# A change to a kernel

A Trainium2 kernel in raw Bass. Each change is traced through the code before it is run; then its result is given, and at the end why.

## The inputs

From the reference program:

~~~python
kernel_name = 'mk_adj_preln_d1_adj_256_28811c'
_drawn_inputs = setup_inputs
def setup_inputs(seed: int = 0):
    np.random.seed(seed)
    _w = jnp.asarray
    def _rec_inputs():
        import jax
        import jax.numpy as jnp
        _gk = jax.random.key(seed)
        x = -0.0005207 + 1.001 * jax.random.normal(jax.random.fold_in(_gk, 1), (8192, 256), jnp.float32)
        _w = (1.0 + jnp.arange(8192, dtype=jnp.float32)) ** -0.5
        _w = _w / _w.mean()
        _pij = jnp.clip(0.000488281 * _w[:, None] * _w[None, :], 0.0, 1.0)
        _a = jax.random.uniform(jax.random.fold_in(_gk, 2), (8192, 8192)) < _pij
        adj = _a.astype(jnp.int32)
        return x, adj
    x, adj = _rec_inputs()
    def _L0_gnn_setup():
        import jax, jax.numpy as jnp
        import numpy as np
        N, IN_DIM, OUT_DIM = (8192, 256, 256)
        NEG_INF = -1000000000.0
        key = jax.random.key(seed)
        k1, k2, k3, k4 = jax.random.split(key, 4)
        X = jax.random.normal(k1, (N, IN_DIM), dtype=jnp.float32)
        A = jax.random.randint(k2, (N, N), 0, 2).astype(jnp.int32)
        W_fc = jax.random.normal(k3, (IN_DIM, OUT_DIM), dtype=jnp.float32) * (1.0 / np.sqrt(IN_DIM))
        b_fc = jnp.zeros((OUT_DIM,), dtype=jnp.float32)
        w_att = jax.random.normal(k4, (2 * OUT_DIM,), dtype=jnp.float32) * (1.0 / np.sqrt(2 * OUT_DIM))
        b_att = jnp.zeros((), dtype=jnp.float32)
        return {'X': X, 'A': A, 'W_fc': W_fc, 'b_fc': b_fc, 'w_att': w_att, 'b_att': b_att}
    _L0_gnn_all = _L0_gnn_setup()
    _L0_gnn_in = {k: v for k, v in _L0_gnn_all.items() if k in ('W_fc', 'b_fc', 'w_att', 'b_att', )}
    del _L0_gnn_all
    return {
        "x": x,
        "adj": adj,
        "L0_gnn_W_fc": _L0_gnn_in["W_fc"],
        "L0_gnn_b_fc": _L0_gnn_in["b_fc"],
        "L0_gnn_w_att": _L0_gnn_in["w_att"],
        "L0_gnn_b_att": _L0_gnn_in["b_att"],
    }
def setup_inputs(seed=0):
    import zlib
    import numpy as np
    out = dict(_drawn_inputs(seed))
    spreads = {'L0_gnn_b_fc': (0.0, 0.1)}
    factors = {}
    for name, (base, spread) in spreads.items():
        noise = np.random.default_rng([zlib.crc32(name.encode()), seed]).standard_normal(out[name].shape)
        drawn = base * np.exp(spread * noise) if base else spread * noise
        out[name] = jnp.asarray(drawn.astype(out[name].dtype))
    for name, factor in factors.items():
        out[name] = (out[name] * factor).astype(out[name].dtype)
    return out
~~~

## The kernel

This version passes the check below.

~~~python
from contextlib import ExitStack
import concourse.bass as bass
from concourse import mybir
ALU = mybir.AluOpType
ACT = mybir.ActivationFunctionType
AX = mybir.AxisListType
F32, F16, I32 = mybir.dt.float32, mybir.dt.float16, mybir.dt.int32
P = 128
N = 8192
D = 256
NT = N // P
KH = D // P
LN_EPS = 1e-5
NV = D + 1
NE = D + 2
GT = 4
NG = NT // GT
DC = GT // 2
Q = 4
QP = P // Q
F = P // QP
CW = N // Q
CWORDS = CW // 2
PAIRS = NT // 2
HALVES = 2
RAW = 2 * F
UNROLL = 8
PIECES = [(t, t + 4) for t in range(0, NT - 8, 4)] + [(NT - 8, NT)]
SHIFT = 4
TOP = 32768.0
TINY = 1e-20
RSTD_STEPS = 5
EPI_STEPS = 5
NEG_INF = -1e9
MAX_SPREAD = 6.0
MAX_DEPTH = 1e8
MIN_G, MAX_G = 1e-12, 1e15
GEN_STEPS = 7
def build(nc, x, adj, w_fc, b_fc, w_att, b_att, scratch, out):
    with ExitStack() as ctx:
        def sb(name, shape, dt=F32):
            return ctx.enter_context(nc.sbuf_tensor(name, shape, dt))
        def sem(name):
            return ctx.enter_context(nc.semaphore(name))
        g_mem = sb("g_mem", [P, SHIFT + NT, NE])
        raw = sb("raw", [P, RAW, CW], I32)
        mask = sb("mask", [P, F, CW], F16)
        turned = sb("turned", [P, 2, CWORDS // QP, F, QP], I32)
        stats = sb("stats", [P, GT, 6])
        mean_var = sb("mean_var", [P, 2, GT, 2])
        neg_mean = sb("neg_mean", [P, 2, GT - DC])
        std = sb("std", [P, 2, GT])
        rstd = sb("rstd", [P, 2, GT])
        var_eps = sb("var_eps", [P, GT])
        newton = sb("newton", [P, GT])
        y_t = sb("y_t", [P, 2, D])
        w_ext = sb("w_ext", [P, KH, NE])
        wa_b = sb("wa_b", [P, 2 * D])
        b_all = sb("b_all", [P, D])
        g_part = sb("g_part", [P, GT, D])
        ident = sb("ident", [P, P])
        ones_n = sb("ones_n", [P, P])
        eps = sb("eps", [P, 1])
        w_norm_sq = sb("w_norm_sq", [P, 1])
        w_norm = sb("w_norm", [P, 1])
        g_bound = sb("g_bound", [P, 1])
        inv_bound = sb("inv_bound", [P, 1])
        e_scale = sb("e_scale", [P, 1])
        extremes = sb("extremes", [P, 3])
        least = sb("least", [P, 2])
        extremes_all = sb("extremes_all", [P, 3])
        shift_terms = sb("shift_terms", [P, 3])
        row_shift = sb("row_shift", [P, 1])
        checks = sb("checks", [P, 4])
        direct = sb("direct", [P, 1], I32)
        neg_m = sb("neg_m", [P, 1])
        e = sb("e", [P, NT])
        es = sb("es", [P, NT])
        den = sb("den", [P, 1])
        rden = sb("rden", [P, 1])
        lonely = sb("lonely", [P, 1])
        scaled = sb("scaled", [P, NV])
        x_in_odd = sb("x_in_odd", [P, GT, D])
        late = sb("late", [P, 2 * GT, D])
        g_ext = g_mem[:, SHIFT:]
        parts = g_mem[:].rearrange("p t c -> p (t c)").bitcast(F16).rearrange("p (t h c) -> p t h c", h=2, c=NE)
        words = mask[:].rearrange("p f c -> p (f c)").bitcast(I32).rearrange("p (f a t) -> p f t a", f=F, a=QP)
        at = turned[:].rearrange("p h t f b -> p (h t f b)").bitcast(F16).rearrange("p (h t m r) -> p h t m r", h=2, m=P, r=2)
        x_in_even = g_mem[:, 0:SHIFT].rearrange("p t c -> p (t c)")[:, 0:GT * D].rearrange("p (n d) -> p n d", n=GT)
        x_in = [x_in_even, x_in_odd]
        y = late[:].rearrange("p (k n) d -> p k n d", k=2)
        x_res, y_out = late[:, 0:2], late[:, 2:4]
        shifted = late[:, 4]
        base = late[:, 5]
        g_sum, g_mean = late[:, 6], late[:, 7]
        w_work = raw[:, F + 2].bitcast(F32).rearrange("p (j k d) -> p j k d", j=4, k=KH)
        w_prod, w_sq = w_work[:, 0:2], w_work[:, 2]
        gen_adj = raw[:, 0:F].rearrange("p f c -> p (f c)")
        gen_edge = gen_adj.bitcast(F32)
        gen_scores = raw[:, F:RAW].rearrange("p f c -> p (f c)").bitcast(F32)
        gen_blocks = gen_scores.rearrange("p (a t) -> p t a", t=NT)
        gen_s_dst = turned[:].rearrange("p h t f b -> p (h t f b)").bitcast(F32)
        gen_turned = y_t[:, :, 0:P]
        row_max, neg_row_max = den, lonely
        acc = ctx.enter_context(nc.psum_tensor("acc", [P, 2, 512], F32))
        turn_acc = ctx.enter_context(nc.psum_tensor("turn_acc", [P, 2, 512], F32))
        g_acc = ctx.enter_context(nc.psum_tensor("g_acc", [P, GT, 512], F32))
        weights_in = sem("weights_in")
        x_in_s = [sem(f"x_in_{k}") for k in range(2)]
        raw_in = [sem(f"raw_in_{k}") for k in range(RAW // 2)]
        x_res_in = [sem(f"x_res_in_{k}") for k in range(2)]
        stored = [sem(f"stored_{k}") for k in range(2)]
        ident_ready = sem("ident_ready")
        consts = sem("consts")
        w_ready = sem("w_ready")
        w_sq_ready = sem("w_sq_ready")
        norms_psum = sem("norms_psum")
        norm_max = sem("norm_max")
        norm_root = sem("norm_root")
        bound_step = sem("bound_step")
        stats_done = sem("stats_done")
        var_ready = sem("var_ready")
        std_ready = sem("std_ready")
        rstd_step = sem("rstd_step")
        neg_mean_ready = sem("neg_mean_ready")
        y_dve = sem("y_dve")
        y_act = sem("y_act")
        yt_psum = sem("yt_psum")
        yt_ready = sem("yt_ready")
        g_psum = sem("g_psum")
        g_ready = sem("g_ready")
        part_sum = sem("part_sum")
        g_sum_ready = sem("g_sum_ready")
        g_mean_psum = sem("g_mean_psum")
        g_mean_ready = sem("g_mean_ready")
        s_max_ready = sem("s_max_ready")
        m_ready = sem("m_ready")
        neg_m_ready = sem("neg_m_ready")
        e_ready = sem("e_ready")
        es_ready = sem("es_ready")
        hi_ready = sem("hi_ready")
        lo_dve = sem("lo_dve")
        scaled_ready = sem("scaled_ready")
        lo_pool = sem("lo_pool")
        masked = sem("masked")
        transposed = sem("transposed")
        summed = sem("summed")
        epi_step = sem("epi_step")
        out_ready = sem("out_ready")
        shift_step = sem("shift_step")
        check_step = sem("check_step")
        gen_setup = sem("gen_setup")
        gen_scratch = sem("gen_scratch")
        gen_s_dst_in = sem("gen_s_dst_in")
        gen_adj_in = sem("gen_adj_in")
        gen_x_in = sem("gen_x_in")
        gen_step = sem("gen_step")
        gen_exp = sem("gen_exp")
        gen_turn_psum = sem("gen_turn_psum")
        gen_turn_ready = sem("gen_turn_ready")
        gen_product = sem("gen_product")
        gen_rest = sem("gen_rest")
        gen_out = sem("gen_out")
        gen_stored = sem("gen_stored")
        x_groups = x.rearrange("(p g n) d -> g p n d", p=P, n=GT)
        x_tiles = x.rearrange("(i p) d -> i p d", p=P)
        out_tiles = out.rearrange("(i p) d -> i p d", p=P)
        adj_quarters = adj.rearrange("(i f b) (q c) -> i q b f c", f=F, b=QP, q=Q)
        adj_rows = adj.rearrange("(p t) j -> t p j", t=NT)
        x_rows = x.rearrange("(p t) d -> t p d", t=NT)
        out_rows = out.rearrange("(p t) d -> t p d", t=NT)
        def load_adjacency(eng, i, slot, half, quadrants):
            for q in quadrants:
                eng.dma_start(raw[q * QP:(q + 1) * QP, slot:slot + 2],
                              adj_quarters[i, q, :, 2 * half:2 * half + 2]).then_inc(raw_in[slot // 2], 16)
        def wait(eng, s, count):
            if not isinstance(count, int) or count > 0:
                eng.wait_ge(s, count)
        def is_direct(eng):
            eng.wait_ge(check_step, 6)
            return eng.value_load(direct[0:1, 0:1], min_val=0, max_val=1)
        block = ctx.enter_context(nc.Block())
        @block.sync
        def _(sp):
            sp.dma_start(x_in[0], x_groups[0]).then_inc(x_in_s[0], 16)
            sp.dma_start(w_ext[:, :, 0:D], w_fc.rearrange("(k p) d -> p k d", p=P)).then_inc(weights_in, 16)
            sp.dma_start(wa_b[:], w_att.partition_broadcast(P)).then_inc(weights_in, 16)
            sp.dma_start(b_all[:], b_fc.partition_broadcast(P)).then_inc(weights_in, 16)
            sp.dma_start(shift_terms[:, 0:1], b_att.partition_broadcast(P)).then_inc(weights_in, 16)
            def load_x(w, slots=(0, 1)):
                for k in slots:
                    wait(sp, y_dve, DC * (2 * w + k - 1))
                    wait(sp, y_act, (GT - DC) * (2 * w + k - 1))
                    sp.dma_start(x_in[k][:], x_groups[2 * w + k]).then_inc(x_in_s[k], 16)
            def load_tile(u, parity, halves=range(HALVES)):
                for half in halves:
                    wait(sp, masked, F * (2 * u + parity - 2) + 2 * half + 2)
                    load_adjacency(sp, 2 * u + parity, F * parity + 2 * half, half, (0, 2))
            load_x(0, slots=(1,))
            load_adjacency(sp, 0, 0, 0, (0, 2))
            load_x(1)
            load_adjacency(sp, 0, 2, 1, (0, 2))
            load_x(2)
            load_adjacency(sp, 1, 4, 0, (0, 2))
            sp.wait_ge(shift_step, 2)
            sp.wait_ge(norms_psum, 1)
            load_adjacency(sp, 1, 6, 1, (0, 2))
            load_x(3)
            load_tile(1, 0, halves=(0,))
            load_x(4)
            load_tile(1, 0, halves=(1,))
            with sp.Fori(5, NG // 2) as w:
                load_x(w)
            def store(i, slot):
                sp.wait_ge(out_ready, i + 1)
                sp.dma_start(out_tiles[i], y_out[:, slot]).then_inc(stored[slot], 16)
            def load_residual(i, slot):
                wait(sp, out_ready, i - 1)
                sp.dma_start(x_res[:, slot], x_tiles[i]).then_inc(x_res_in[slot], 16)
            load_tile(1, 1)
            def direct_rows():
                for parity in range(2):
                    load_residual(parity, parity)
                with sp.Fori(2, PAIRS) as u:
                    for parity in range(2):
                        load_tile(u, parity)
                        store(2 * u + parity - 4, parity)
                        load_residual(2 * u + parity - 2, parity)
                for i in range(NT - 4, NT):
                    store(i, i % 2)
                    if i + 2 < NT:
                        load_residual(i + 2, i % 2)
                for slot in range(2):
                    sp.wait_ge(stored[slot], 16 * (NT // 2))
            def general_rows():
                sp.wait_ge(gen_setup, 1)
                sp.dma_start(scratch.rearrange("(p t) -> p t", t=NT), es[:]).then_inc(gen_scratch, 16)
                sp.wait_ge(gen_scratch, 16)
                sp.wait_ge(transposed, 2 * F)
                sp.dma_start(gen_s_dst, scratch.partition_broadcast(P)).then_inc(gen_s_dst_in, 16)
                for slot in range(RAW // 2):
                    sp.wait_ge(raw_in[slot], 16 * Q * 2)
                def row_tile(w):
                    wait(sp, gen_step, GEN_STEPS * (w - 1) + 4)
                    sp.dma_start(gen_adj, adj_rows[w]).then_inc(gen_adj_in, 16)
                    wait(sp, gen_out, w)
                    sp.dma_start(x_res[:, 0], x_rows[w]).then_inc(gen_x_in, 16)
                    sp.wait_ge(gen_out, w + 1)
                    sp.dma_start(out_rows[w], y_out[:, 0]).then_inc(gen_stored, 16)
                row_tile(0)
                with sp.Fori(1, NT) as w:
                    row_tile(w)
                sp.wait_ge(gen_stored, 16 * NT)
            with sp.If(is_direct(sp) > 0):
                direct_rows()
            with sp.Else():
                general_rows()
        @block.gpsimd
        def _(pool):
            nc.gpsimd.memset(ident[:], 0.0).then_inc(ident_ready, 1)
            pool.wait_ge(ident_ready, 1)
            nc.gpsimd.affine_select(out=ident[:], in_=ident[:], compare_op=ALU.not_equal, fill=1.0, base=0,
                                    pattern=[[-1, P]], channel_multiplier=1).then_inc(ident_ready, 1)
            pool.wait_ge(g_ready, GT)
            nc.gpsimd.tensor_copy(g_part[:], g_ext[:, 0:GT, 0:D]).then_inc(part_sum, 1)
            def add_group(g):
                pool.wait_ge(g_ready, GT * (g + 1))
                pool.wait_ge(part_sum, g)
                nc.gpsimd.tensor_tensor(g_part[:], g_part[:], g_ext[:, bass.ds(g * GT, GT), 0:D], ALU.add).then_inc(part_sum, 1)
            with pool.Fori(1, NG - 1) as g:
                add_group(g)
            pool.wait_ge(s_max_ready, 3)
            nc.gpsimd.partition_all_reduce(extremes_all[:], extremes[:], P, bass.bass_isa.ReduceOp.max).then_inc(m_ready, 1)
            add_group(NG - 1)
            def direct_low_parts():
                def low_part(g):
                    t = 4 * g + 3
                    pool.wait_ge(hi_ready, t + 1)
                    nc.gpsimd.tensor_tensor(scaled[:], g_ext[:, t, 0:NV], es[:, bass.ds(t, 1)].to_broadcast([P, NV]), ALU.mult).then_inc(scaled_ready, 1)
                    pool.wait_ge(scaled_ready, g + 1)
                    nc.gpsimd.tensor_tensor(parts[:, t, 1, 0:NV], scaled[:], parts[:, t, 0, 0:NV], ALU.subtract).then_inc(lo_pool, 1)
                with pool.Fori(0, NT // 8) as w:
                    for half in range(2):
                        low_part(2 * w + half)
            with pool.If(is_direct(pool) > 0):
                direct_low_parts()
        @block.tensor
        def _(pe):
            pe.wait_ge(w_sq_ready, 1)
            pe.wait_ge(consts, 2)
            for k in range(KH):
                mm = nc.tensor.matmul(g_acc[:, 0, 0:D], ones_n[:], w_sq[:, k], start=(k == 0), stop=(k == KH - 1))
            mm.then_inc(norms_psum, 1)
            pe.wait_ge(norm_max, 1)
            pe.wait_ge(ident_ready, 2)
            pe.wait_ge(w_ready, 1)
            def turn(w, m):
                t = 2 * GT * w + m
                g, n = 2 * w + m // GT, m % GT
                if n < DC:
                    pe.wait_ge(y_dve, DC * g + n + 1)
                else:
                    pe.wait_ge(y_act, (GT - DC) * g + n - DC + 1)
                wait(pe, yt_ready, t - 1)
                for k in range(KH):
                    mm = nc.tensor.transpose(turn_acc[:, m % 2, k * P:(k + 1) * P],
                                             y[:, m // GT % 2, m % GT, k * P:(k + 1) * P], ident[:])
                mm.then_inc(yt_psum, 1)
            def times_w(w, m):
                t = 2 * GT * w + m
                pe.wait_ge(yt_ready, t + 1)
                wait(pe, g_ready, t - GT + 1)
                for k in range(KH):
                    mm = nc.tensor.matmul(g_acc[:, m % GT, 0:NE], y_t[:, m % 2, k * P:(k + 1) * P], w_ext[:, k],
                                          start=(k == 0), stop=(k == KH - 1))
                mm.then_inc(g_psum, 1)
            def two_groups(w, last=False):
                for m in range(2 * GT):
                    if not (last and m == 2 * GT - 1):
                        turn(w, m + 1)
                    times_w(w, m)
            turn(0, 0)
            two_groups(0)
            with pe.Fori(1, NG // 2 - 1) as w:
                two_groups(w)
            two_groups(NG // 2 - 1, last=True)
            def product(parity, t, part):
                return nc.tensor.matmul(acc[:, parity, 0:NV], at[:, parity, t // 2, :, t % 2], parts[:, t, part, 0:NV],
                                        start=(t == 0 and part == 0), stop=(t == NT - 1 and part == 1))
            def direct_products():
                pe.wait_ge(transposed, 2 * F)
                for first, end in PIECES:
                    pe.wait_ge(lo_dve, 3 * end // 4)
                    pe.wait_ge(lo_pool, end // 4)
                    for parity in range(2):
                        for t in range(first, end):
                            for part in range(2):
                                mm = product(parity, t, part)
                        if end == NT:
                            mm.then_inc(summed, 1)
                    if end == NT // 2:
                        pe.wait_ge(g_sum_ready, 1)
                        nc.tensor.matmul(g_acc[:, 0, 0:D], ones_n[:], g_sum, start=True, stop=True).then_inc(g_mean_psum, 1)
                with pe.Fori(1, PAIRS) as u:
                    for parity in range(2):
                        i = 2 * u + parity
                        pe.wait_ge(transposed, F * (i + 1))
                        pe.wait_ge(out_ready, i - 1)
                        for t in range(NT):
                            for part in range(2):
                                mm = product(parity, t, part)
                        mm.then_inc(summed, 1)
            def general_products():
                pe.wait_ge(g_ready, NT)
                pe.wait_ge(gen_setup, 3)
                def row_tile(w):
                    pe.wait_ge(gen_exp, w + 1)
                    wait(pe, gen_out, w)
                    for t in range(NT + 1):
                        if t < NT:
                            wait(pe, gen_turn_ready, NT * w + t - 1)
                            nc.tensor.transpose(turn_acc[:, t % 2, 0:P], gen_blocks[:, t], ident[:]).then_inc(gen_turn_psum, 1)
                        if t > 0:
                            pe.wait_ge(gen_turn_ready, NT * w + t)
                            nc.tensor.matmul(acc[:, 0, 0:NV], gen_turned[:, (t - 1) % 2], g_ext[:, t - 1, 0:NV],
                                             start=(t == 1), stop=(t == NT)).then_inc(gen_product, 1)
                row_tile(0)
                with pe.Fori(1, NT) as w:
                    row_tile(w)
            with pe.If(is_direct(pe) > 0):
                direct_products()
            with pe.Else():
                general_products()
        @block.scalar
        def _(act):
            for i, half in ((0, 0), (0, 1), (1, 0)):
                load_adjacency(act, i, F * i + 2 * half, half, (1, 3))
            act.wait_ge(consts, 2)
            def deviation(w, k):
                g = 2 * w + k
                act.wait_ge(var_ready, GT * (g + 1))
                wait(act, rstd_step, RSTD_STEPS * (g - 1))
                nc.scalar.activation(std[:, k], mean_var[:, k, :, 1], ACT.Sqrt, bias=eps[:, 0:1]).then_inc(std_ready, 1)
            def centre(w, k, n):
                g = 2 * w + k
                act.wait_ge(neg_mean_ready, g + 1)
                wait(act, yt_psum, GT * (g - 1))
                nc.scalar.activation(y[:, k, n], x_in[k][:, n], ACT.Relu, bias=neg_mean[:, k, n - DC:n - DC + 1]).then_inc(y_act, 1)
            def turned_y(t, slot):
                act.wait_ge(yt_psum, t + 1)
                wait(act, g_psum, t - 1)
                nc.scalar.activation(y_t[:, slot], turn_acc[:, slot, 0:D], ACT.Copy).then_inc(yt_ready, 1)
            def scaled_g(g, k, n):
                act.wait_ge(g_psum, GT * g + n + 1)
                act.wait_ge(rstd_step, RSTD_STEPS * (g + 1))
                nc.scalar.activation(g_ext[:, GT * g + n], g_acc[:, n, 0:NE], ACT.Copy, scale=rstd[:, k, n:n + 1]).then_inc(g_ready, 1)
            def group(w, k, last=False):
                g = 2 * w + k
                deviation(w, k)
                if last:
                    act.preload_act_table(ACT.Exp)
                for n in range(DC, GT):
                    centre(w, k, n)
                for n in range(GT):
                    turned_y(GT * g + n, n % 2)
                    if not isinstance(g, int) or g > 0:
                        scaled_g(g - 1, 1 - k, n)
            group(0, 0)
            act.wait_ge(norm_max, 1)
            nc.scalar.activation(w_norm[:], w_norm_sq[:], ACT.Sqrt, scale=float(D * N)).then_inc(norm_root, 1)
            act.wait_ge(shift_step, 2)
            load_adjacency(act, 1, 6, 1, (1, 3))
            group(0, 1)
            def load_ahead(parity, half):
                act.wait_ge(masked, F * parity + 2 * half + 2)
                load_adjacency(act, 2 + parity, F * parity + 2 * half, half, (1, 3))
            with act.Fori(1, 3) as w:
                for k in range(2):
                    group(w, k)
            for half in range(HALVES):
                for k in range(2):
                    group(3 + half, k)
                load_ahead(0, half)
            with act.Fori(5, NG // 2 - 1) as w:
                for k in range(2):
                    group(w, k)
            group(NG // 2 - 1, 0)
            group(NG // 2 - 1, 1, last=True)
            for n in range(GT):
                scaled_g(NG - 1, 1, n)
            act.wait_ge(neg_m_ready, 1)
            nc.scalar.activation(e[:], g_ext[:, :, D], ACT.Exp, bias=neg_m[:, 0:1]).then_inc(e_ready, 1)
            for half in range(HALVES):
                load_ahead(1, half)
            def high_part(w, n):
                t = UNROLL * w + n
                before = UNROLL // 4 * w + n // 4 - 1
                if n % 4 < 3:
                    wait(act, lo_dve, 3 * before + n % 4 + 1)
                else:
                    wait(act, lo_pool, before + 1)
                nc.scalar.activation(parts[:, t, 0, 0:NV], g_ext[:, t, 0:NV], ACT.Copy, scale=es[:, bass.ds(t, 1)]).then_inc(hi_ready, 1)
            def direct_parts():
                act.wait_ge(es_ready, 2)
                for n in range(UNROLL):
                    high_part(0, n)
                with act.Fori(1, NT // UNROLL - 1) as w:
                    for n in range(UNROLL):
                        high_part(w, n)
                act.wait_ge(part_sum, NG)
                for n in range(UNROLL):
                    high_part(NT // UNROLL - 1, n)
                with act.Fori(2, PAIRS) as u:
                    for parity in range(2):
                        for half in range(HALVES):
                            act.wait_ge(masked, F * (2 * u + parity - 2) + 2 * half + 2)
                            load_adjacency(act, 2 * u + parity, F * parity + 2 * half, half, (1, 3))
            def general_exponentials():
                def row_tile(w):
                    act.wait_ge(gen_step, GEN_STEPS * w + 6)
                    nc.scalar.activation(gen_scores, gen_scores, ACT.Exp, bias=neg_row_max[:, 0:1]).then_inc(gen_exp, 1)
                    for t in range(NT):
                        act.wait_ge(gen_turn_psum, NT * w + t + 1)
                        wait(act, gen_product, NT * w + t - 1)
                        nc.scalar.activation(gen_turned[:, t % 2], turn_acc[:, t % 2, 0:P], ACT.Copy).then_inc(gen_turn_ready, 1)
                row_tile(0)
                with act.Fori(1, NT) as w:
                    row_tile(w)
            with act.If(is_direct(act) > 0):
                direct_parts()
            with act.Else():
                general_exponentials()
        @block.vector
        def _(dve):
            nc.vector.memset(ones_n[:], 1.0 / N).then_inc(consts, 1)
            nc.vector.memset(eps[:], LN_EPS).then_inc(consts, 1)
            def statistics(g, k, n):
                nc.vector.bn_stats(stats[:, n], x_in[k][:, n]).then_inc(stats_done, 1)
            def aggregate(k, n):
                nc.vector.bn_aggr(mean_var[:, k, n], stats[:, n]).then_inc(var_ready, 1)
            def centre(k, n):
                nc.vector.tensor_scalar(y[:, k, n], x_in[k][:, n], mean_var[:, k, n, 0:1], 0.0,
                                        ALU.subtract, ALU.max).then_inc(y_dve, 1)
            def newton_step(g, k, step):
                if step == 0:
                    dve.wait_ge(std_ready, g + 1)
                    wait(dve, g_ready, GT * (g - 1))
                    nc.vector.reciprocal(rstd[:, k], std[:, k]).then_inc(rstd_step, 1)
                if step == 1:
                    dve.wait_ge(rstd_step, RSTD_STEPS * g + 1)
                    nc.vector.tensor_tensor(newton[:], rstd[:, k], rstd[:, k], ALU.mult).then_inc(rstd_step, 1)
                    nc.vector.tensor_scalar(var_eps[:], mean_var[:, k, :, 1], LN_EPS, None, ALU.add).then_inc(rstd_step, 1)
                if step == 2:
                    dve.wait_ge(rstd_step, RSTD_STEPS * g + 3)
                    nc.vector.scalar_tensor_tensor(newton[:], newton[:], -0.5, var_eps[:], ALU.mult, ALU.mult).then_inc(rstd_step, 1)
                if step == 3:
                    dve.wait_ge(rstd_step, RSTD_STEPS * g + 4)
                    nc.vector.scalar_tensor_tensor(rstd[:, k], newton[:], 1.5, rstd[:, k], ALU.add, ALU.mult).then_inc(rstd_step, 1)
            def group(w, k):
                g = 2 * w + k
                dve.wait_ge(x_in_s[k], 16 * (w + 1))
                before = not isinstance(g, int) or g > 0
                for n in range(GT + 1):
                    if n < GT:
                        statistics(g, k, n)
                        if before:
                            newton_step(g - 1, 1 - k, n)
                    if n > 0:
                        dve.wait_ge(stats_done, GT * g + n)
                        aggregate(k, n - 1)
                dve.wait_ge(var_ready, GT * (g + 1))
                wait(dve, y_act, (GT - DC) * (g - 1))
                nc.vector.tensor_scalar(neg_mean[:, k], mean_var[:, k, DC:GT, 0], -1.0, None, ALU.mult).then_inc(neg_mean_ready, 1)
                wait(dve, yt_psum, GT * (g - 1))
                for n in range(DC):
                    centre(k, n)
            def weights():
                dve.wait_ge(weights_in, 64)
                nc.vector.tensor_tensor(w_sq, w_ext[:, :, 0:D], w_ext[:, :, 0:D], ALU.mult).then_inc(w_sq_ready, 1)
                for j, half in ((0, 1), (1, 0)):
                    for k in range(KH):
                        last = nc.vector.tensor_tensor_reduce(out=w_prod[:, j, k], in0=w_ext[:, k, 0:D],
                                                              in1=wa_b[:, half * D:(half + 1) * D],
                                                              scale=1.0, scalar=0.0, op0=ALU.mult, op1=ALU.add,
                                                              accum_out=w_ext[:, k, D + j:D + j + 1])
                last.then_inc(w_ready, 1)
            def shift():
                dve.wait_ge(w_ready, 1)
                for j in range(2):
                    nc.vector.tensor_tensor_reduce(out=w_prod[:, j, 0], in0=b_all[:], in1=wa_b[:, j * D:(j + 1) * D],
                                                   scale=1.0, scalar=0.0, op0=ALU.mult, op1=ALU.add,
                                                   accum_out=shift_terms[:, 1 + j:2 + j]).then_inc(shift_step, 1)
                dve.wait_ge(shift_step, 2)
                nc.vector.tensor_reduce(row_shift[:], shift_terms[:], AX.X, ALU.add).then_inc(shift_step, 1)
            def bound():
                dve.wait_ge(norms_psum, 1)
                nc.vector.tensor_reduce(w_norm_sq[:], g_acc[:, 0, 0:D], AX.X, ALU.max).then_inc(norm_max, 1)
                dve.wait_ge(norm_root, 1)
                nc.vector.tensor_scalar(g_bound[:], w_norm[:], TINY, None, ALU.max).then_inc(bound_step, 1)
                dve.wait_ge(bound_step, 1)
                nc.vector.reciprocal(inv_bound[:], g_bound[:]).then_inc(bound_step, 1)
                dve.wait_ge(bound_step, 2)
                nc.vector.tensor_scalar(e_scale[:], inv_bound[:], TOP, None, ALU.mult).then_inc(bound_step, 1)
            def make_mask(i, f, slot, use):
                dve.wait_ge(raw_in[slot // 2], 16 * Q * use)
                wait(dve, transposed, F * (i - 1) + f + 1)
                nc.vector.tensor_scalar(mask[:, f], raw[:, slot], 0.0, None, ALU.is_gt).then_inc(masked, 1)
            def transpose_mask(i, parity, f):
                dve.wait_ge(masked, F * i + f + 1)
                wait(dve, summed, i - 1)
                nc.vector.transpose(turned[:, parity, :, f], words[:, f]).then_inc(transposed, 1)
            def first_masks(j):
                i, f = j // (2 * F), j % F
                if j // F % 2 == 0:
                    make_mask(i, f, F * i + f, 1)
                else:
                    transpose_mask(i, i, f)
            group(0, 0)
            weights()
            shift()
            dve.wait_ge(ident_ready, 2)
            bound()
            group(0, 1)
            for j in range(2, NG):
                group(j // 2, j % 2)
                first_masks(j - 2)
            for step in range(GT):
                newton_step(NG - 1, 1, step)
            for j in range(NG - 2, 4 * F):
                first_masks(j)
            dve.wait_ge(g_ready, NT)
            nc.vector.tensor_reduce(extremes[:, 0:1], g_ext[:, :, D], AX.X, ALU.max).then_inc(s_max_ready, 1)
            nc.vector.tensor_reduce(least[:], g_ext[:, :, D:NE].rearrange("p t c -> p c t"), AX.X, ALU.min).then_inc(s_max_ready, 1)
            dve.wait_ge(s_max_ready, 2)
            nc.vector.tensor_scalar(extremes[:, 1:3], least[:], -1.0, None, ALU.mult).then_inc(s_max_ready, 1)
            dve.wait_ge(m_ready, 1)
            nc.vector.tensor_scalar(neg_m[:], extremes_all[:, 0:1], -1.0, None, ALU.mult).then_inc(neg_m_ready, 1)
            spread, depth = checks[:, 0:1], checks[:, 1:2]
            nc.vector.tensor_scalar(spread, extremes_all[:, 0:1], extremes_all[:, 1:2], MAX_SPREAD, ALU.add, ALU.is_le).then_inc(check_step, 1)
            dve.wait_ge(shift_step, 3)
            nc.vector.scalar_tensor_tensor(depth, extremes_all[:, 1:2], extremes_all[:, 2:3], row_shift[:],
                                           ALU.add, ALU.subtract).then_inc(check_step, 1)
            dve.wait_ge(check_step, 2)
            nc.vector.tensor_scalar(depth, depth, MAX_DEPTH, None, ALU.is_le).then_inc(check_step, 1)
            dve.wait_ge(bound_step, 3)
            nc.vector.tensor_scalar(checks[:, 2:3], g_bound[:], MIN_G, None, ALU.is_ge).then_inc(check_step, 1)
            nc.vector.tensor_scalar(checks[:, 3:4], g_bound[:], MAX_G, None, ALU.is_le).then_inc(check_step, 1)
            dve.wait_ge(check_step, 5)
            nc.vector.tensor_reduce(direct[:], checks[:], AX.X, ALU.min).then_inc(check_step, 1)
            def low_part(t):
                dve.wait_ge(hi_ready, t + 1)
                nc.vector.scalar_tensor_tensor(parts[:, t, 1, 0:NV], g_ext[:, t, 0:NV], es[:, bass.ds(t, 1)], parts[:, t, 0, 0:NV],
                                               ALU.mult, ALU.subtract).then_inc(lo_dve, 1)
            def epilogue(u, parity):
                i = 2 * u + parity
                dve.wait_ge(x_res_in[parity], 16 * (u + 1))
                nc.vector.tensor_tensor(shifted, x_res[:, parity], b_all[:], ALU.add).then_inc(epi_step, 1)
                dve.wait_ge(summed, i + 1)
                nc.vector.tensor_scalar(lonely[:], acc[:, parity, D:NV], 0.0, None, ALU.is_equal).then_inc(epi_step, 1)
                nc.vector.tensor_scalar(den[:], acc[:, parity, D:NV], TINY, inv_bound[:, 0:1], ALU.max, ALU.mult).then_inc(epi_step, 1)
                dve.wait_ge(epi_step, EPI_STEPS * i + 3)
                nc.vector.reciprocal(rden[:], den[:]).then_inc(epi_step, 1)
                nc.vector.scalar_tensor_tensor(base, g_mean, lonely[:, 0:1], shifted, ALU.mult, ALU.add).then_inc(epi_step, 1)
                dve.wait_ge(epi_step, EPI_STEPS * i + 5)
                wait(dve, stored[parity], 16 * u)
                nc.vector.scalar_tensor_tensor(y_out[:, parity], acc[:, parity, 0:D], rden[:, 0:1], base,
                                               ALU.mult, ALU.add).then_inc(out_ready, 1)
            def pair(u):
                for parity in range(2):
                    i = 2 * u + parity
                    for f in range(F):
                        make_mask(i, f, F * parity + f, u + 1)
                    epilogue(u - 1, parity)
                    for f in range(F):
                        transpose_mask(i, parity, f)
            def direct_rows():
                dve.wait_ge(e_ready, 1)
                nc.vector.tensor_scalar(es[:], e[:], e_scale[:, 0:1], None, ALU.mult).then_inc(es_ready, 1)
                nc.vector.tensor_scalar(g_ext[:, :, D], e[:], 0.0, g_bound[:, 0:1], ALU.mult, ALU.add).then_inc(es_ready, 1)
                dve.wait_ge(es_ready, 2)
                for f in range(F):
                    with dve.Fori(f * NT // UNROLL // F, (f + 1) * NT // UNROLL // F) as w:
                        for n in range(UNROLL):
                            if n % 4 < 3:
                                low_part(UNROLL * w + n)
                    if f == 0:
                        dve.wait_ge(part_sum, NG)
                        nc.vector.tensor_reduce(g_sum, g_part[:].rearrange("p n d -> p d n"), AX.X, ALU.add).then_inc(g_sum_ready, 1)
                    make_mask(2, f, f, 2)
                dve.wait_ge(g_mean_psum, 1)
                nc.vector.tensor_copy(g_mean, g_acc[:, 0, 0:D]).then_inc(g_mean_ready, 1)
                for f in range(F):
                    transpose_mask(2, 0, f)
                epilogue(0, 0)
                for f in range(F):
                    make_mask(3, f, F + f, 2)
                epilogue(0, 1)
                for f in range(F):
                    transpose_mask(3, 1, f)
                with dve.Fori(2, PAIRS) as u:
                    pair(u)
                for parity in range(2):
                    epilogue(PAIRS - 1, parity)
            def general_rows():
                dve.wait_ge(e_ready, 1)
                nc.vector.tensor_copy(es[:], g_ext[:, :, D]).then_inc(gen_setup, 1)
                nc.vector.tensor_scalar(e[:], g_ext[:, :, D + 1], row_shift[:, 0:1], None, ALU.add).then_inc(gen_setup, 1)
                dve.wait_ge(gen_setup, 2)
                nc.vector.memset(g_ext[:, :, D], 1.0).then_inc(gen_setup, 1)
                dve.wait_ge(gen_s_dst_in, 16)
                def row_tile(w):
                    dve.wait_ge(gen_adj_in, 16 * (w + 1))
                    nc.vector.tensor_scalar(gen_edge, gen_adj, 0.0, None, ALU.is_gt).then_inc(gen_step, 1)
                    dve.wait_ge(gen_step, GEN_STEPS * w + 1)
                    wait(dve, gen_product, NT * w)
                    nc.vector.scalar_tensor_tensor(gen_scores, gen_s_dst, e[:, bass.ds(w, 1)], gen_edge,
                                                   ALU.add, ALU.mult).then_inc(gen_step, 1)
                    dve.wait_ge(gen_step, GEN_STEPS * w + 2)
                    nc.vector.tensor_scalar(gen_edge, gen_edge, 1.0, -NEG_INF, ALU.subtract, ALU.mult).then_inc(gen_step, 1)
                    dve.wait_ge(gen_step, GEN_STEPS * w + 3)
                    nc.vector.tensor_tensor(gen_scores, gen_scores, gen_edge, ALU.add).then_inc(gen_step, 1)
                    dve.wait_ge(gen_step, GEN_STEPS * w + 4)
                    nc.vector.tensor_reduce(row_max[:], gen_scores, AX.X, ALU.max).then_inc(gen_step, 1)
                    dve.wait_ge(gen_step, GEN_STEPS * w + 5)
                    nc.vector.tensor_scalar(neg_row_max[:], row_max[:], -1.0, None, ALU.mult).then_inc(gen_step, 1)
                    dve.wait_ge(gen_x_in, 16 * (w + 1))
                    nc.vector.tensor_tensor(shifted, x_res[:, 0], b_all[:], ALU.add).then_inc(gen_step, 1)
                    dve.wait_ge(gen_product, NT * (w + 1))
                    nc.vector.reciprocal(rden[:], acc[:, 0, D:NV]).then_inc(gen_rest, 1)
                    dve.wait_ge(gen_rest, w + 1)
                    dve.wait_ge(gen_step, GEN_STEPS * (w + 1))
                    wait(dve, gen_stored, 16 * w)
                    nc.vector.scalar_tensor_tensor(y_out[:, 0], acc[:, 0, 0:D], rden[:, 0:1], shifted,
                                                   ALU.mult, ALU.add).then_inc(gen_out, 1)
                row_tile(0)
                with dve.Fori(1, NT) as w:
                    row_tile(w)
            with dve.If(is_direct(dve) > 0):
                direct_rows()
            with dve.Else():
                general_rows()
_INS = ["x", "adj", "L0_gnn_W_fc", "L0_gnn_b_fc", "L0_gnn_w_att", "L0_gnn_b_att"]
def kernel(**inputs):
    import numpy as np
    import concourse.bacc as bacc
    from concourse.bass_utils import run_bass_kernel_spmd
    nc = bacc.Bacc("TRN2", target_bir_lowering=False, num_devices=1)
    arrays, args = {}, []
    for name in _INS:
        a = np.ascontiguousarray(inputs[name])
        if a.ndim == 0:
            a = a.reshape(1)
        arrays[name] = a
        args.append(nc.dram_tensor(name, a.shape, mybir.dt.from_np(a.dtype), kind="ExternalInput").ap())
    args.append(nc.dram_tensor("scratch", (N,), F32, kind="Internal").ap())
    args.append(nc.dram_tensor("out", (N, D), F32, kind="ExternalOutput").ap())
    build(nc, *args)
    r = run_bass_kernel_spmd(nc, [arrays], core_ids=[0])
    return r.results[0]["out"]
~~~

## The check

Each version is built for the chip and then run in the instruction-level simulator with its race detector on. The run must end, and the outputs must be finite and agree with the reference within bounds. A version can fail by a data race, a semaphore race, a deadlock, NaN or inf, wrong values, a read of memory that it has not written, or a refusal by the build. The simulator fills memory that was never written with NaN and refuses most reads of bytes that still belong to an earlier tile.

## Change 1, to the kernel above

~~~diff
--- before.py
+++ after.py
@@ -25,8 +25,10 @@
 HALVES = 2
 RAW = 2 * F
 UNROLL = 8
+POOL_PART = 2
+DVE_PARTS = [0, 1, 3]
 PIECES = [(t, t + 4) for t in range(0, NT - 8, 4)] + [(NT - 8, NT)]
-SHIFT = 4
+SHIFT = 8
 TOP = 32768.0
 TINY = 1e-20
 RSTD_STEPS = 5
@@ -80,14 +82,13 @@
         rden = sb("rden", [P, 1])
         lonely = sb("lonely", [P, 1])
         scaled = sb("scaled", [P, NV])
-        x_in_odd = sb("x_in_odd", [P, GT, D])
         late = sb("late", [P, 2 * GT, D])
         g_ext = g_mem[:, SHIFT:]
         parts = g_mem[:].rearrange("p t c -> p (t c)").bitcast(F16).rearrange("p (t h c) -> p t h c", h=2, c=NE)
         words = mask[:].rearrange("p f c -> p (f c)").bitcast(I32).rearrange("p (f a t) -> p f t a", f=F, a=QP)
         at = turned[:].rearrange("p h t f b -> p (h t f b)").bitcast(F16).rearrange("p (h t m r) -> p h t m r", h=2, m=P, r=2)
-        x_in_even = g_mem[:, 0:SHIFT].rearrange("p t c -> p (t c)")[:, 0:GT * D].rearrange("p (n d) -> p n d", n=GT)
-        x_in = [x_in_even, x_in_odd]
+        x_in = [g_mem[:, GT * k:GT * (k + 1)].rearrange("p t c -> p (t c)")[:, 0:GT * D].rearrange("p (n d) -> p n d", n=GT)
+                for k in range(2)]
         y = late[:].rearrange("p (k n) d -> p k n d", k=2)
         x_res, y_out = late[:, 0:2], late[:, 2:4]
         shifted = late[:, 4]
@@ -274,7 +275,7 @@
             add_group(NG - 1)
             def direct_low_parts():
                 def low_part(g):
-                    t = 4 * g + 3
+                    t = 4 * g + POOL_PART
                     pool.wait_ge(hi_ready, t + 1)
                     nc.gpsimd.tensor_tensor(scaled[:], g_ext[:, t, 0:NV], es[:, bass.ds(t, 1)].to_broadcast([P, NV]), ALU.mult).then_inc(scaled_ready, 1)
                     pool.wait_ge(scaled_ready, g + 1)
@@ -394,17 +395,21 @@
                 act.wait_ge(g_psum, GT * g + n + 1)
                 act.wait_ge(rstd_step, RSTD_STEPS * (g + 1))
                 nc.scalar.activation(g_ext[:, GT * g + n], g_acc[:, n, 0:NE], ACT.Copy, scale=rstd[:, k, n:n + 1]).then_inc(g_ready, 1)
-            def group(w, k, last=False):
-                g = 2 * w + k
+            def prepare(w, k, last=False):
                 deviation(w, k)
                 if last:
                     act.preload_act_table(ACT.Exp)
                 for n in range(DC, GT):
                     centre(w, k, n)
+            def group(w, k, end=None):
+                g = 2 * w + k
                 for n in range(GT):
                     turned_y(GT * g + n, n % 2)
                     if not isinstance(g, int) or g > 0:
                         scaled_g(g - 1, 1 - k, n)
+                    if n == 1 and end != "last":
+                        prepare(w + k, 1 - k, last=(end == "next to last"))
+            prepare(0, 0)
             group(0, 0)
             act.wait_ge(norm_max, 1)
             nc.scalar.activation(w_norm[:], w_norm_sq[:], ACT.Sqrt, scale=float(D * N)).then_inc(norm_root, 1)
@@ -424,8 +429,8 @@
             with act.Fori(5, NG // 2 - 1) as w:
                 for k in range(2):
                     group(w, k)
-            group(NG // 2 - 1, 0)
-            group(NG // 2 - 1, 1, last=True)
+            group(NG // 2 - 1, 0, end="next to last")
+            group(NG // 2 - 1, 1, end="last")
             for n in range(GT):
                 scaled_g(NG - 1, 1, n)
             act.wait_ge(neg_m_ready, 1)
@@ -434,11 +439,11 @@
                 load_ahead(1, half)
             def high_part(w, n):
                 t = UNROLL * w + n
-                before = UNROLL // 4 * w + n // 4 - 1
-                if n % 4 < 3:
-                    wait(act, lo_dve, 3 * before + n % 4 + 1)
+                before = UNROLL // 4 * w + (n - SHIFT) // 4
+                if n % 4 == POOL_PART:
+                    wait(act, lo_pool, before + 1)
                 else:
-                    wait(act, lo_pool, before + 1)
+                    wait(act, lo_dve, 3 * before + DVE_PARTS.index(n % 4) + 1)
                 nc.scalar.activation(parts[:, t, 0, 0:NV], g_ext[:, t, 0:NV], ACT.Copy, scale=es[:, bass.ds(t, 1)]).then_inc(hi_ready, 1)
             def direct_parts():
                 act.wait_ge(es_ready, 2)
@@ -621,7 +626,7 @@
                 for f in range(F):
                     with dve.Fori(f * NT // UNROLL // F, (f + 1) * NT // UNROLL // F) as w:
                         for n in range(UNROLL):
-                            if n % 4 < 3:
+                            if n % 4 != POOL_PART:
                                 low_part(UNROLL * w + n)
                     if f == 0:
                         dve.wait_ge(part_sum, NG)
~~~

### Trace

1. The hunks, in order.
 - Constants: `POOL_PART = 2` and `DVE_PARTS = [0, 1, 3]` are new, and `SHIFT` goes from 4 to 8. This touches `g_mem`, `g_ext` and `parts`.
 - Buffers: `x_in_odd` is removed. `x_in[0]` and `x_in[1]` become views of `g_mem` slots 0-3 and 4-7.
 - Pool `low_part`: `t = 4 * g + POOL_PART`. This touches `scaled`, `parts` and `lo_pool`.
 - ACT `group`: `deviation` and the `centre` calls move into `prepare`, which is called after `n == 1` for the following group, with `prepare(0, 0)` up front. This touches `std`, `y`, `std_ready` and `y_act`.
 - ACT end of the group sequence: the arguments become `end="next to last"` and `end="last"`.
 - ACT `high_part`: new waits on `lo_pool` and `lo_dve`.
 - DVE direct rows: `if n % 4 != POOL_PART`.

2. Space. `g_mem` grows from 68*1032 = 70176 to 72*1032 = 74304 bytes, while `x_in_odd` frees 4096, so the net is +32.
 - Large tensors: `g_mem` 74304, `raw` 65536, `mask` 16384, `turned` 32768, sum 188992.
 - Next: `late` 8192, `g_part` 4096, `y_t` 2048, `w_ext` 2064, `wa_b` 2048, `b_all` 1024, `ident` and `ones_n` 1024, `scaled` 1028, `e` and `es` 512, sum 22036.
 - Small ones: `stats` 96, `mean_var` 64, `neg_mean` 16, `std` and `rstd` 64, `var_eps` and `newton` 32, the remaining narrow ones about 108, sum 380.
 - The total is 211408 of about 208 KiB (the usable space that the Trainium skill's SBUF page leaves). Padding some twenty narrow tensors to 32 bytes adds about 600, which still fits.

3. New `x_in` views. Four slots hold 4*258 = 1032 floats, of which 1024 are used, so `x_in[1]` ends inside slot 7 and `g_ext` begins at slot 8. `scaled_g` writes from slot 8 on. Does `high_part` overwrite live x? Parts 0-7 cover slots 0-7, and `act.wait_ge(es_ready, 2)` comes after every group. By then ACT has waited for `yt_psum` of tile 63, which PE reached only after `y_dve` and `y_act` of group 15. The reads are over.

4. The alias distance. `parts[:, t]` occupies slot t, which is `g_ext[:, t - 8]`. With w=1, n=0 (t=8), `before` = 2 + (-8)//4 = 0 and the wait is `lo_dve` >= 1, low part 0. With n=2 (t=10) it is `lo_pool` >= 1, low part 2. With n=3 it is `lo_dve` >= 3, low part 3. With w=4, n=5 (t=37), `before` = 7 and the wait is 3*7+2 = 23: DVE has finished seven triples plus parts 28 and 29, and 29 = 37-8. With w=7, n=7 (t=63), `before` = 13 and the wait is 42, low part 55. For w=0 all counts are at most 0, so `wait` skips them. The waits match the distance.

5. Readers of `g_ext` on Pool. Before w=7, t is at most 55 and overwrites `g_ext` up to 47. `m_ready` comes after `add_group` for groups up to 14 (tiles up to 59), and it gates `neg_m_ready` and `e_ready`. The last eight parts overwrite `g_ext` 48-55, after `part_sum` NG. This closes.

6. PE piece counts. At `end` = 4, `lo_dve` >= 3 means parts 0, 1, 3, and `lo_pool` >= 1 means part 2. At `end` = 64 they are 48 and 16. Both agree with the new split.

7. `prepare` in steady state. In ACT group g the call after n=1 is for g+1: k=0 gives (w, 1), k=1 gives (w+1, 0). It waits `var_ready` 4(g+2), `rstd_step` 5g, `neg_mean_ready` g+2 and `yt_psum` 4g. DVE group g+1 needs `std_ready` g+1, issued in ACT group g-1, and `g_ready` 4(g-1), also finished by ACT group g-1. Its `neg_mean` wait is `y_act` 2g, likewise already supplied. The middle of the pipeline can advance.

8. Does the beginning advance too? It differs, because work stands between groups 0 and 1 on both engines. ACT order is now `prepare(0, 0)`, then `group(0, 0)`, then `act.wait_ge(norm_max, 1)`, then the Sqrt of `w_norm_sq` with `.then_inc(norm_root, 1)`.
 Inside `group(0, 0)`: `turned_y(0)`, `turned_y(1)`, then `if n == 1 and end != "last"` holds since `end` is None, so `prepare(0, 1)` runs. Its `deviation(0, 1)` has g=1 and executes `act.wait_ge(var_ready, GT * (g + 1))`, that is `var_ready` >= 8.

9. Who raises `var_ready` to 8? Only `aggregate` on DVE, four per DVE group. DVE order is `group(0, 0)` (count 4), `weights()`, `shift()`, `dve.wait_ge(ident_ready, 2)`, `bound()`, `group(0, 1)` (count 8).
 `bound()` waits `norms_psum` 1, which PE supplies from `w_sq_ready` and `consts`. It raises `norm_max`, then executes `dve.wait_ge(norm_root, 1)`.

10. `norm_root` has one increment, on the ACT activation after `group(0, 0)`. ACT is held inside that group at `var_ready` >= 8 and the count stays at 4. DVE is held at `norm_root` >= 1 and the count stays at 0. Could the ACT queue pass the held wait? No: the Trainium skill's TensorE page gives ACT and DVE strict FIFO queues, and both streams are written in this order. No other engine increments either semaphore. In the old order `deviation` for group 1 stood after the `norm_root` activation, so the cycle did not exist.

11. Is anything earlier able to fail? `prepare(0, 0)` needs `var_ready` 4 and `neg_mean_ready` 1, both from DVE `group(0, 0)`, whose waits are `x_in_s[0]`, `stats_done` and its own `var_ready`. PE transposes tiles 0 and 1 into the two `turn_acc` banks, after `norm_max` 1, which DVE raises before its stuck wait. `turned_y(0)` and `turned_y(1)` therefore complete and ACT does reach the stuck wait. No unordered access appears on that stretch.

12. The later ACT order would hold otherwise: the Exp preload falls after the Sqrt of group 15's `deviation`, and `end="last"` calls no further `prepare`.

13. Weighing. The slot shift, its waits and the space close. The cycle between ACT (`var_ready` >= 8) and DVE (`norm_root` >= 1) depends on no timing and is met near the start, before any output is written. The forecast is a deadlock.

Verdict before the run: it deadlocks (chance of passing: 2 in 100).

### Result

The version deadlocked.

~~~text
DeadlockException: Deadlock detected!
simulate(): machine quiescent with 29 timeline(s) still parked — deadlock:
  core 0 I-1945: parked on SemWait { wait: SyncWait { sync_type: semaphore, id: 120, ant_name: Some("var_ready"), wait_mode: sem_ge_imm, wait_value: Some(8), wait_reg: None }, receive_overhead_ns: 8 }
  core 0 I-315: parked on SemWait { wait: SyncWait { sync_type: semaphore, id: 129, ant_name: Some("g_ready"), wait_mode: sem_ge_imm, wait_value: Some(4), wait_reg: None }, receive_overhead_ns: 35 }
  core 0 I-3493: parked on SemWait { wait: SyncWait { sync_type: semaphore, id: 117, ant_name: Some("norm_root"), wait_mode: sem_ge_imm, wait_value: Some(1), wait_reg: None }, receive_overhead_ns: 7 }
[cut]
~~~

## Trying a fix

Steps 8 to 10 found this cycle. I-1945 is ACT at `var_ready` >= 8, I-3493 is DVE at `norm_root` >= 1; I-315, at `g_ready` >= 4, only follows. The `norm_root` Sqrt must precede the early `prepare(0, 1)` inside `group(0, 0)`.

~~~diff
--- before.py
+++ after.py
@@ -411,7 +411,7 @@
                         prepare(w + k, 1 - k, last=(end == "next to last"))
             prepare(0, 0)
-            group(0, 0)
             act.wait_ge(norm_max, 1)
             nc.scalar.activation(w_norm[:], w_norm_sq[:], ACT.Sqrt, scale=float(D * N)).then_inc(norm_root, 1)
+            group(0, 0)
             act.wait_ge(shift_step, 2)
             load_adjacency(act, 1, 6, 1, (1, 3))
~~~

`norm_max` needs only DVE `group(0, 0)`, `weights()` and the PE norms, none of which waits for `turned_y`. ACT can then raise `norm_root`, and DVE brings `var_ready` to 8 in `group(0, 1)`. The adjacency load stays behind `norm_max` and `shift_step`. No count or buffer changes. The remaining risk is a hidden fault in the eight-slot alias or the later `prepare` order; their waits recount correctly, so a pass is expected. Chance of passing: 92 in 100.

The patched version failed with a data race.

~~~text
RaceCondition: Single-core race (core 0)
WRITE(scaled) without proper synchronization with prior op READ(scaled) which is Pool instruction #42, but this WRITE is only synchronized with Pool instructions through #41.
Prior Instruction I-387 :  PL TensorTensor out=[dt.float16@g_mem_set:R[Pool_tmp_398][[37152, 128], [1, 257]]] in=[dt.float32@scaled_set:[[257, 128], [1, 257]], dt.float16@g_mem_set:R[Pool_tmp_392][[37152, 128], [1, 257]]] op=AluOpType.subtract  update:S[lo_pool]++1
Current Instruction I-405 :  PL TensorTensor out=[dt.float32@scaled_set:[[257, 128], [1, 257]]] in=[dt.float32@g_mem_set:R[Pool_tmp_414][[18576, 128], [1, 257]], dt.float32@es_set:R[Pool_tmp_418][[64, 128], [0, 257]]] op=AluOpType.mult  update:S[scaled_ready]++1
~~~

### A second try, on top of the first

The first fault is gone; a second one that it hid now shows. I-387 is the Pool subtract that reads `scaled` and raises `lo_pool`; I-405 is a later multiply that overwrites `scaled`, ordered only through #41, not #42. With `SHIFT = 4`, `high_part` of tile 4g + 3 waited for `lo_pool` >= g, so Pool's `hi_ready` wait also covered its preceding subtract. With `SHIFT = 8`, tile 4g + 2 waits for only g - 1, since (n - SHIFT) // 4 lies two groups back. `scaled_ready` counts multiplies alone. Pool must therefore wait for its own subtract: `lo_pool` >= g + 1 at the end of `low_part`. Raising the ACT wait would undo the longer distance. DVE's low part has no scratch, so it needs no such wait.

~~~diff
--- before.py
+++ after.py
@@ -281,4 +281,5 @@
                     pool.wait_ge(scaled_ready, g + 1)
                     nc.gpsimd.tensor_tensor(parts[:, t, 1, 0:NV], scaled[:], parts[:, t, 0, 0:NV], ALU.subtract).then_inc(lo_pool, 1)
+                    pool.wait_ge(lo_pool, g + 1)
                 with pool.Fori(0, NT // 8) as w:
                     for half in range(2):
~~~

Each wait names the count reached by the subtract just issued, 1 to 16, so it cannot hold Pool for another engine and every next write of `scaled` follows the last read. `lo_pool` keeps 16 increments, so the ACT and PE waits stay valid. A third fault could still sit in the direct rows, but the eight-slot reads and writes recount as ordered. A pass is likely. Chance of passing: 91 in 100.

The patched version passed the check.

The run confirms that both patches together end the hang and the race; neither was passed alone, and no chip ran the patched version. They cure both faults and keep the change. Given up: ACT's first `turned_y` calls now stand behind the `norm_root` Sqrt. They depended on `norm_max` before, because PE waits for it before its first transpose. Pool's last wait protects no later write of `scaled`. The first forecast's "needs only" is false: `bound()` also stands behind `shift()` and `dve.wait_ge(ident_ready, 2)`. Its list of remaining risks left out `scaled`.

## Why change 1 failed

First fault: two in-order streams hang when each waits for an increment written later in the other. The order comes from the code, and step 10 rules out overtaking. In the passing kernel, `deviation` for group 1 stood after the `norm_root` activation. A chip would hang too (not run).

Second fault, seen only once the first was gone: a scratch buffer may be rewritten only after its last read is known to be complete, and the check does not take program order on Pool as that proof. `scaled` never had a wait of its own for this. It was protected by the alias distance: the high part that Pool waited for had itself waited for the preceding subtract. Doubling the distance kept every alias wait right and removed that indirect protection. The added wait names the protection directly, whatever `SHIFT` is. The Trainium skill's GPSIMD page says that each core finishes its share of one instruction before it starts the next. The subtract and the next multiply give each core the same partitions of `scaled`, so a chip would probably not have shown this second fault (inferred, not run).

The trace in hindsight. The forecast of a deadlock was right, by the real cause; steps 8 to 10 decided it. The space sum in step 2 (188992 + 22036 + 380 = 211408) and the waits in step 4 (1, 23, 42) recount correctly. Step 13 goes too far in saying that the slot shift and its waits close: they close for `g_ext` and `parts`, but not for `scaled`, which step 1 lists and no later step follows. The failing run stopped before any high part and could not show this; the run after the first patch did. The patched version keeps the shift of 8 and the high-part waits of step 4, and passes with them.

To carry over. When work for the next group is hoisted into the current one on one engine, walk the first trip on both engines, including one-off handshakes between the peeled groups. When a wait is loosened to a longer distance, list every buffer that the old wait protected indirectly, scratch buffers included, not just the one whose distance changed.
